# Windowed self-attention and cross-attention followed by a top-2 mixture of experts

A Trainium2 kernel in raw Bass, and a series of changes to it. Each change is traced through the code, then its result is given.

The kernel runs a self-attention and a cross-attention layer over 32 tiles of 128 tokens, then sends each token to two of eight experts and adds the results back. Each engine walks its own generator of steps (`pe_step`, `act_step`, `pool_step`, `dve_step`), and one step c handles several tiles at different stages. `attend` loops over the self steps, interleaves the last six of them with the first six cross steps at each `yield`, and then loops over the cross steps. PE fills PSUM, ScalarE copies and exponentiates, DVE reduces, normalises and adds residuals, and Pool spreads keys over heads and scatters rows through indirect DMA to `sent` and `results`. Semaphores that count finished tiles order the engines, and `v_bank_read` and `v_bank_written` guard a PSUM bank that several results share.

## The inputs

The reference program's inputs, by name, type and shape:

~~~text
x: float32 [32, 128, 128]
ctx_1024: float32 [32, 128, 128]
L0_attn_w_qkv: float32 [384, 128]
L0_attn_w_out: float32 [128, 128]
L0_xattn_Wq: float32 [128, 128]
L0_xattn_bq: float32 [128]
L0_xattn_Wk: float32 [128, 128]
L0_xattn_bk: float32 [128]
L0_xattn_Wv: float32 [128, 128]
L0_xattn_bv: float32 [128]
L0_xattn_Wo: float32 [128, 128]
L0_xattn_bo: float32 [128]
L0_ffn_gate_w: float32 [128, 8]
L0_ffn_w1: float32 [8, 128, 512]
L0_ffn_w2: float32 [8, 512, 128]
~~~

## The kernel

This version passes the check below. Parts that the changes do not touch are left out, as marked.

~~~python
import math
from itertools import zip_longest
import numpy as np
import concourse.bass as bass
from concourse import mybir
P = 128
B = 32
HEADS, HD = 16, 8
BLK = 32
NBLK = P // BLK
G = 4
NG = HEADS // G
WIN = 2 * BLK
CHUNKS = 2 * NG
VD = HD + 1
VROW = G * VD
HALF = NG // 2
SELF_WINDOW, CROSS_WINDOW = 32, 16
SCALE = 1.0 / math.sqrt(HD)
EPS = 1e-5
MASKED = -1e30
E, F, TOPK = 8, 512, 2
FC = F // P
TOKENS = B * P
CAP = TOKENS + P
ROW = P + 4
BLOCKS = (TOKENS * TOPK + E * (P - 1)) // P
U = 8
C_IDENT = 0
C_COS = C_IDENT + P
C_SIN = C_COS + P
C_MASKS = C_SIN + P
C_HEAD = C_MASKS + 4 * WIN
C_BEFORE = C_HEAD + G
C_IOTA = C_BEFORE + P
C_ROWNO = C_IOTA + E
C_REGION = C_ROWNO + 1
C_END = C_REGION + E
BLOCK_ORDER = (0, 2, 1, 3)
# ... lines 40 to 67 left out
def build(nc, x_in, ctxT_in, consts_in, wself_in, wcross_in, cols_in, rows_in, gate_in, w1_in, w2_in, out):
    from contextlib import ExitStack
    F32, BF16, I32, U32 = mybir.dt.float32, mybir.dt.bfloat16, mybir.dt.int32, mybir.dt.uint32
    ALU, ACT, AX = mybir.AluOpType, mybir.ActivationFunctionType, mybir.AxisListType
    ctx = ExitStack()
    with ctx:
        def sb(name, shape, dt=F32):
            return ctx.enter_context(nc.sbuf_tensor(name, shape, dt))
        def pb(name):
            return ctx.enter_context(nc.psum_tensor(name, [P, 512], F32))
        def sem(name):
            return ctx.enter_context(nc.semaphore(name))
        sent = nc.dram_tensor("sent_rows", [(E + 1) * CAP, ROW], F32, kind="Internal").ap()
        results = nc.dram_tensor("expert_results", [TOPK * TOKENS, P], F32, kind="Internal").ap()
# ... lines 82 to 117 left out
        p_scores = ctx.enter_context(nc.psum_tensor("p_scores", [P, HEADS, P], F32))
# ... lines 119 to 161 left out
        CH = 4
# ... lines 163 to 195 left out
        def cv(at, n):
            return consts[:, at:at + n]
        def x_of(n):
            return x[:, bass.ts(n, P)]
        ident = cv(C_IDENT, P)
        def natural(tile):
            return tile.rearrange("p (lo hi k) -> p hi lo k", lo=2, k=BLK)
        def group_cols(tile, g):
            return tile.rearrange("p (r g d) -> p r g d", g=G, d=HD)[:, :, g, :]
        FIRST = -5
        TURN = 4
        LOOP_FROM = (2, 8)
        LAST = (B, B + 5)
        def emit(*steps_at_once):
            for _ in zip_longest(*steps_at_once):
                pass
        def attend(eng, self_step, cross_step):
            def looped(step, first, loop_from, end):
                turns = (B - 5 - loop_from) // TURN
                for c in range(first, loop_from):
                    emit(step(0, c))
                with eng.Fori(0, turns) as h:
                    for c in range(loop_from, loop_from + TURN):
                        emit(step(h, c))
                for c in range(loop_from + TURN * turns, end):
                    emit(step(0, c))
            looped(self_step, FIRST, LOOP_FROM[0], B + FIRST)
            eng.wait_ge(s_w, 16 * 4)
            for c in range(B + FIRST, LAST[0] + 1):
                emit(self_step(0, c), cross_step(0, c - B))
            looped(cross_step, LAST[0] + 1 - B, LOOP_FROM[1], LAST[1] + 1)
        def runs(h, c, lead):
            return not isinstance(h, int) or 0 <= c + lead < B
        def wait(eng, s, value):
            if not isinstance(value, int) or value > 0:
                eng.wait_ge(s, value)
        def plain(eng):
            eng.sem_inc(s_plain, 1)
        POOL_CHUNKS = (2, 5)
        DVE_CHUNKS = tuple(t for t in range(B // CH) if t not in POOL_CHUNKS)
        def add_results(eng, compute, chunks, s_added):
            for m, t in enumerate(chunks):
                part = x[:, t * CH * P:(t + 1) * CH * P].rearrange("p (b d) -> p b d", d=P)
                eng.wait_ge(s_read[t], 16 * TOPK)
                for k in range(TOPK):
                    if k:
                        eng.wait_ge(s_added, TOPK * m + k)
                    compute.tensor_tensor(part, part, back[:, t, k, :, :], ALU.add).then_inc(s_added, 1)
        def send_pads(eng, experts):
            eng.wait_ge(s_pads, 3)
            for e in experts:
                first = eng.value_load(region_end[0:1, e:e + 1], min_val=e * CAP, max_val=(e + 1) * CAP - P)
                eng.dma_start(sent[bass.ds(first, P), :], pad_row[:, :]).then_inc(s_padsent, 16)
        @block.sync
        def _(sp):
# ... lines 251 to 262 left out
            with sp.Fori(1, B // 2) as h:
              for slot in range(2):
                  sp.wait_ge(s_vraw, 2 * h + (B + slot - 1))
                  sp.dma_start(ctxT[:, slot, :], ctxT_in[bass.ds(2 * h + slot, 1)].rearrange("o p t -> (o p) t")).then_inc(s_ctx[slot], 16)
            send_pads(sp, range(E // 2))
# ... lines 268 to 281 left out
        def attention(kind):
# ... lines 283 to 288 left out
            def exists(h, c, lead):
                return not isinstance(h, int) or 0 <= base + c + lead < 2 * B
            def folds_bias(h, c):
                return not own and isinstance(h, int) and c == FIRST
            def pe_step(h, c):
                def at(lead):
                    return TURN * h + (c + lead)
                def count(lead):
                    return TURN * h + (c + lead + base)
                def v_bank_read():
                    if isinstance(h, int) and base + c == B + FIRST + 1:
                        nc.tensor.wait_ge(s_bvo_sb, 1)
                    if exists(h, c, 1):
                        wait(nc.tensor, s_v, count(1) + 1)
                    if exists(h, c, 2):
                        wait(nc.tensor, s_xT, count(2) + 1)
                    if not own and runs(h, c, -3):
                        nc.tensor.wait_ge(s_x3T, at(-3) + 1)
                if runs(h, c, 1):
                    n = count(1)
                    for half in range(2):
                        wait(nc.tensor, s_probs, 2 * n - 1 + half)
                        plain(nc.tensor)
                        for r in range(2 * half, 2 * half + 2):
                            for j in range(NBLK):
                                nc.tensor.matmul(p_scores[j * BLK:(j + 1) * BLK, r * G:(r + 1) * G, 0:WIN],
                                                 ident_bf[r * BLK:(r + 1) * BLK, r * BLK:(r + 1) * BLK],
                                                 masks_bf[r * BLK:(r + 1) * BLK, kind, int(j == 0), :].unsqueeze(1).to_broadcast([BLK, G, WIN]),
                                                 start=True, stop=False, skip_group_check=True)
                    nc.tensor.wait_ge(s_spread, n + 1)
                    plain(nc.tensor)
                    for half in range(2):
                        for r in range(2 * half, 2 * half + 2):
                            for j in range(NBLK):
                                mm = nc.tensor.matmul(p_scores[j * BLK:(j + 1) * BLK, r * G:(r + 1) * G, 0:WIN],
                                                      qk[r * BLK:(r + 1) * BLK, 0, j * BLK:(j + 1) * BLK],
                                                      k_heads[r * BLK:(r + 1) * BLK, :, j * BLK:j * BLK + WIN],
                                                      start=False, stop=False, skip_group_check=True)
                        mm.then_inc(s_scores, 1)
                yield
                if runs(h, c, 2):
# ... lines 330 to 344 left out
                if runs(h, c, -1):
                    n = count(-1)
                    nc.tensor.wait_ge(s_att, n + 1)
                    wait(nc.tensor, s_aT, n)
                    wait(nc.tensor, s_res, n)
                    nc.tensor.transpose(p_attT, att[:, :], ident).then_inc(s_aTraw, 1)
                yield
                if runs(h, c, 0):
                    n = count(0)
                    nc.tensor.wait_ge(s_probs, 2 * n + 1)
                    wait(nc.tensor, s_pT, 2 * n)
                    turn_probs(0).then_inc(s_pTraw, 1)
                yield
                if runs(h, c, 1):
# ... lines 359 to 371 left out
                if runs(h, c, -1):
                    nc.tensor.matmul(p_proj, attT[:, :], wo, start=True, stop=True).then_inc(s_proj, 1)
                yield
                if runs(h, c, 0):
                    n = count(0)
                    nc.tensor.wait_ge(s_probs, 2 * n + 2)
                    nc.tensor.wait_ge(s_pT, 2 * n + 1)
                    turn_probs(1).then_inc(s_pTraw, 1)
                yield
                if runs(h, c, 2):
                    v_bank_read()
                    src = xnT[:, (c + 2) % 2, :] if own else ctxT[:, (c + 2) % 2, :]
                    for b in range(NBLK):
                        pos = b if own else BLOCK_ORDER.index(b)
                        for g in range(G):
                            mm = nc.tensor.matmul(p_v[g * BLK:(g + 1) * BLK, b * BLK:(b + 1) * BLK],
                                                  src[:, pos * BLK:(pos + 1) * BLK], group_cols(wv, g), start=True, stop=True)
                    mm.then_inc(s_vraw, 1)
                if not own and runs(h, c, -2):
                    n = at(-2)
# ... lines 392 to 397 left out
                    nc.tensor.wait_ge(s_xn, n + 1)
                    nc.tensor.transpose(p_xT, xn[:, (c + 3) % 2, :], ident).then_inc(s_xTraw, 1)
                if folds_bias(h, c):
                    v_bank_read()
                    nc.tensor.matmul(p_bvo, bvcol[:, 0:1].to_broadcast([P, P]), wo, start=True, stop=True).then_inc(s_bvo, 1)
                yield
                if runs(h, c, 0):
                    n = count(0)
                    slot = c % 4
                    nc.tensor.wait_ge(s_v, n + 1)
                    wait(nc.tensor, s_att, n)
                    wait(nc.tensor, s_res, n)
                    if not own:
                        route_bank(nc.tensor, h, c)
                    for r in range(NG):
                        if r % HALF == 0:
                            nc.tensor.wait_ge(s_pT, 2 * n + 1 + r // HALF)
                        for ks in range(2):
                            for j in range(NBLK):
                                mm = nc.tensor.matmul(p_att[j * BLK:(j + 1) * BLK, r * VROW:(r + 1) * VROW],
                                                      probsT[:, 4 * (r // HALF) + 2 * ks + r % HALF, j * BLK:(j + 1) * BLK],
                                                      values[:, slot, j + ks, r, :, :],
                                                      start=(ks == 0), stop=(ks == 1), skip_group_check=True)
                    mm.then_inc(s_attraw, 1)
            def turn_probs(half):
                for i in range(CHUNKS // 2):
                    ks, r = i // 2, i % 2
                    mm = nc.tensor.transpose(p_probsT[:, i * P:(i + 1) * P],
                                             probs[:, half, ks, r * G:(r + 1) * G, :].rearrange("p g k -> p (g k)"), ident)
                return mm
            def act_step(h, c):
                def at(lead):
                    return TURN * h + (c + lead)
                def count(lead):
                    return TURN * h + (c + lead + base)
                def v_bank_written():
                    if isinstance(h, int) and base + c == B + FIRST:
                        nc.scalar.wait_ge(s_bvo, 1)
                    if exists(h, c, 2):
                        wait(nc.scalar, s_vraw, count(2) + 1)
                    if exists(h, c, 3):
                        wait(nc.scalar, s_xTraw, count(3) + 1)
                    if not own and runs(h, c, -2):
                        nc.scalar.wait_ge(s_x3Traw, at(-2) + 1)
                def copy_probsT(half):
                    n = count(0)
                    nc.scalar.wait_ge(s_pTraw, 2 * n + 1 + half)
                    nc.scalar.copy(probsT[:, 4 * half:4 * half + 4, :],
                                   p_probsT[:, :].rearrange("p (m q) -> p m q", q=P)).then_inc(s_pT, 1)
                def exponent(half):
                    n = count(1)
                    nc.scalar.wait_ge(s_shifted, 2 * n + 1 + half)
                    wait(nc.scalar, s_pTraw, 2 * n - 1 + half)
                    nc.scalar.activation(probs[:, half, :, :, :].rearrange("p s h k -> p h s k"),
                                         p_scores[:, half * 8:half * 8 + 8, 0:WIN].rearrange("p h (s k) -> p h s k", s=2),
                                         ACT.Exp, scale=SCALE).then_inc(s_probs, 1)
                if not own and runs(h, c, 2):
                    n = count(2)
                    nc.scalar.wait_ge(s_qkraw, n + 1)
                    wait(nc.scalar, s_spread, n)
                    wait(nc.scalar, s_scores, 2 * n)
                    nc.scalar.activation(qk[:, 1, :], p_qk[:, P:2 * P], ACT.Identity, bias=cols[:, 1:2])
                    nc.scalar.activation(qk[:, 0, :], p_qk[:, 0:P], ACT.Identity, bias=cols[:, 0:1]).then_inc(s_qk, 1)
                yield
                if runs(h, c, -1):
                    n = count(-1)
                    nc.scalar.wait_ge(s_aTraw, n + 1)
                    wait(nc.scalar, s_proj, n)
                    nc.scalar.copy(attT[:, :], p_attT).then_inc(s_aT, 1)
                yield
                if runs(h, c, 0):
                    wait(nc.scalar, s_attraw, count(0))
                    copy_probsT(0)
                yield
                if runs(h, c, 1):
                    exponent(0)
                yield
                if runs(h, c, 0):
                    copy_probsT(1)
                yield
                if runs(h, c, 1):
                    exponent(1)
                yield
                if runs(h, c, 3):
                    n = count(3)
                    v_bank_written()
                    wait(nc.scalar, s_vraw, n - 1)
                    nc.scalar.copy(xnT[:, (c + 3) % 2, :], p_xT).then_inc(s_xT, 1)
                if not own and runs(h, c, -2):
                    v_bank_written()
                    wait(nc.scalar, s_gate, at(-2))
                    nc.scalar.copy(x3T[:, :], p_x3T).then_inc(s_x3T, 1)
                if runs(h, c, 2):
                    n = count(2)
                    slot = (c + 2) % 4
                    v_bank_written()
                    wait(nc.scalar, s_attraw, n - 3)
                    if n_is_first(n):
                        nc.scalar.wait_ge(s_zero, 6)
                    for g in range(G):
                        lo = g * BLK
                        a = nc.scalar.copy(values[lo:lo + BLK, slot, 1:, :, g, 0:HD],
                                           p_v[lo:lo + BLK, :].rearrange("p (b r d) -> p b r d", b=NBLK, d=HD))
                    a.then_inc(s_v, 1)
                if folds_bias(h, c):
                    v_bank_written()
                    nc.scalar.copy(bv_out[:, :], p_bvo).then_inc(s_bvo_sb, 1)
                if not own:
                    fill_rows(h, c)
                    ratio_act(h, c)
            def pool_step(h, c):
                def count(lead):
                    return TURN * h + (c + lead + base)
                if folds_bias(h, c):
                    nc.gpsimd.wait_ge(s_bvo_sb, 1)
                    nc.gpsimd.tensor_tensor(rows[:, P:2 * P], rows[:, P:2 * P], bv_out[:, :], ALU.add).then_inc(s_bias, 1)
                    nc.gpsimd.wait_ge(s_bias, 1)
                if runs(h, c, 2):
                    n = count(2)
                    nc.gpsimd.wait_ge(s_qk, n + 1)
                    wait(nc.gpsimd, s_scores, 2 * n)
                    nc.gpsimd.tensor_tensor(k_heads[:, :, BLK:], qk[:, 1:2, :].to_broadcast([P, G, P]),
                                            cv(C_HEAD, G).unsqueeze(2).to_broadcast([P, G, P]), ALU.mult).then_inc(s_spread, 1)
                if not own and (not isinstance(h, int) or c <= B):
                    route_pool(h, c, [c - 6])
                yield
                if not own and runs(h, c, 4):
                    nc.gpsimd.wait_ge(s_xn, count(4) + 1)
                    nc.gpsimd.tensor_tensor(x_of(TURN * h + (c + 4)), x_of(TURN * h + (c + 4)), rows[:, P:2 * P], ALU.add).then_inc(s_bo, 1)
                yield
                if runs(h, c, 5) or (not own and runs(h, c, -1)):
# ... lines 529 to 535 left out
                    nc.gpsimd.tensor_tensor(var_eps[:, 0:both], mean_var[:, 0:both, 1:2].squeeze(2),
                                            eps[:, 0:1].to_broadcast([P, both]), ALU.add).then_inc(s_ve, 1)
                    nc.gpsimd.wait_ge(s_ve, n + 1)
                    nc.gpsimd.tensor_tensor(rstd[:, 0:both], var_eps[:, 0:both], minus_half[:, 0:1].to_broadcast([P, both]), ALU.pow).then_inc(s_rstd, 1)
                if not own and isinstance(h, int) and c >= B and c % 2 == 0:
                    route_pool(h, c, [c - 5] if c == B else [c - 6, c - 5])
            def add_result(h, c):
                if runs(h, c, -1):
                    n = TURN * h + (c - 1 + base)
                    nc.vector.wait_ge(s_proj, n + 1)
                    if not own:
                        nc.vector.wait_ge(s_bo, n - base + 1)
                    nc.vector.tensor_tensor(x_of(TURN * h + (c - 1)), x_of(TURN * h + (c - 1)), p_proj, ALU.add).then_inc(s_res, 1)
            def normalise(h, c):
                norm_now, norm3_now = runs(h, c, 4), not own and runs(h, c, -2)
                if norm_now or norm3_now:
# ... lines 552 to 554 left out
                    if norm_now:
                        wait(nc.vector, s_xTraw, n - 1)
                        nc.vector.tensor_scalar(xn[:, c % 2, :], x_of(TURN * h + (c + 4)), mean_var[:, 0, 0:1], rstd[:, 0:1],
                                                    ALU.subtract, ALU.mult).then_inc(s_xn, 1)
                    if norm3_now:
                        wait(nc.vector, s_rows, TURN * h + (c - 5))
                        nc.vector.tensor_scalar(xn3[:, (c - 2) % 4, :], x_of(TURN * h + (c - 2)), mean_var[:, 1, 0:1], rstd[:, 1:2],
                                                    ALU.subtract, ALU.mult).then_inc(s_xn3, 1)
            def turn_qk(h, c):
                if not runs(h, c, 2):
                    return
                n = TURN * h + (c + 2 + base)
                nc.vector.wait_ge(s_qkraw, n + 1)
                wait(nc.vector, s_spread, n)
                wait(nc.vector, s_scores, 2 * n)
                pq = p_qk[:, :].rearrange("p (t f k) -> p t f k", t=2, f=2)
                nc.vector.tensor_tensor(turned_cos[:, :, :], pq[:, 0], cv(C_COS, P).unsqueeze(1).to_broadcast([P, 2, P]), ALU.mult)
                nc.vector.tensor_tensor(turned_sin[:, :, :], pq[:, 1], cv(C_SIN, P).unsqueeze(1).to_broadcast([P, 2, P]), ALU.mult).then_inc(s_rot, 1)
                nc.vector.wait_ge(s_rot, n + 1)
                nc.vector.tensor_tensor(qk[:, :, :], turned_cos[:, :, :], turned_sin[:, :, :], ALU.add).then_inc(s_qk, 1)
            def dve_step(h, c):
                def at(lead):
                    return TURN * h + (c + lead)
                def count(lead):
                    return TURN * h + (c + lead + base)
                if runs(h, c, 1):
                    n = count(1)
                    for half in range(2):
                        nc.vector.wait_ge(s_scores, 2 * n + 1 + half)
                        wait(nc.vector, s_shifted, 2 * n - 1 + half)
                        nc.vector.tensor_reduce(shift[:, half * 8:half * 8 + 8], p_scores[:, half * 8:half * 8 + 8, 0:WIN],
                                                AX.X, ALU.max).then_inc(s_max, 1)
                yield
                if own:
                    turn_qk(h, c)
                add_result(h, c)
                normalise(h, c)
                if not own:
                    route_dve_bank(h, c)
                    route_dve(h, c)
                yield
                if runs(h, c, 5) or (not own and runs(h, c, -1)):
                    n = count(5)
                    wait(nc.vector, s_rstd, n)
                    if runs(h, c, 5):
                        if own and isinstance(h, int) and c == -1:
                            nc.vector.wait_ge(s_x[1], 64)
                        plain(nc.vector)
                        nc.vector.bn_stats(stats[:, 0, :], x_of(at(5))).then_inc(s_stats, 1)
                    if not own and runs(h, c, -1):
                        nc.vector.wait_ge(s_res, count(-1) + 1)
                        plain(nc.vector)
                        nc.vector.bn_stats(stats[:, 1, :], x_of(at(-1))).then_inc(s_st3, 1)
                    if runs(h, c, 5):
                        nc.vector.wait_ge(s_stats, n + 1)
                        plain(nc.vector)
                        a = nc.vector.bn_aggr(mean_var[:, 0, :], stats[:, 0, :])
                    if not own and runs(h, c, -1):
                        nc.vector.wait_ge(s_st3, at(-1) + 1)
                        plain(nc.vector)
                        a = nc.vector.bn_aggr(mean_var[:, 1, :], stats[:, 1, :])
                    a.then_inc(s_mv, 1)
                yield
                if runs(h, c, 0):
                    n = count(0)
                    nc.vector.wait_ge(s_attraw, n + 1)
                    heads = p_att.rearrange("p (h v) -> p h v", v=VD)
                    nc.vector.reciprocal(inv_sum[:, :, :], heads[:, :, HD:VD]).then_inc(s_inv, 1)
                    nc.vector.wait_ge(s_inv, n + 1)
                    wait(nc.vector, s_aTraw, n)
                    nc.vector.tensor_tensor(att[:, :].rearrange("p (h d) -> p h d", d=HD), heads[:, :, 0:HD],
                                            inv_sum[:, :, :].to_broadcast([P, HEADS, HD]), ALU.mult).then_inc(s_att, 1)
            return pe_step, act_step, pool_step, dve_step
        def n_is_first(n):
            return isinstance(n, int) and n == 0
        CHOOSE_STEPS, PLACE_STEPS = 6, 8
        def choosing(h, c):
            if c % 2 == 0 and runs(h, c, -4):
                return True, TURN // 2 * h + (c - 4) // 2
            return False, None
        def placing(h, c):
            if c % 2 == 1 and runs(h, c, -5):
                return True, TURN // 2 * h + (c - 5) // 2
            return False, None
        def route_pe(h, c):
            n = TURN * h + (c - 3)
            if runs(h, c, -3):
# ... lines 642 to 648 left out
                t = (c - 3) % 2
                nc.tensor.matmul(p_logits[:, t * E:(t + 1) * E], x3T[:, :], gate[:, :], start=True, stop=True).then_inc(s_gate, 1)
            now, pair = placing(h, c)
            if now:
# ... lines 653 to 660 left out
        def route_bank(eng, h, c):
            now, pair = choosing(h, c)
            if now:
                eng.wait_ge(s_choose, CHOOSE_STEPS * pair + 1)
            now, pair = placing(h, c)
            if now:
                eng.wait_ge(s_begun, pair + 1)
        def route_act(h, c):
            if runs(h, c, -2):
                n = TURN * h + (c - 2)
                nc.scalar.wait_ge(s_x3Traw, n + 1)
                wait(nc.scalar, s_gate, n)
                nc.scalar.copy(x3T[:, :], p_x3T).then_inc(s_x3T, 1)
        def fill_rows(h, c):
            if runs(h, c, -4):
                n = TURN * h + (c - 4)
                t = c % 4
                if not isinstance(h, int) or c - 4 >= 4:
                    nc.scalar.wait_ge(s_sent[t], 32 * h + 32 * ((c - 4) // 4))
                nc.scalar.wait_ge(s_xn3, n + 1)
                nc.scalar.copy(row[:, t, :, 0:P], xn3[:, t:t + 1, :].to_broadcast([P, TOPK, P])).then_inc(s_rows, 1)
        def ratio_act(h, c):
            now, pair = choosing(h, c)
            if now:
                nc.scalar.wait_ge(s_choose, CHOOSE_STEPS * pair + 3)
                wait(nc.scalar, s_place, PLACE_STEPS * pair - PLACE_STEPS + 4)
                for t in range(2):
                    a = nc.scalar.activation(ratio[:, t, :], top[:, t, 0:1], ACT.Exp, bias=top[:, t, 1:2], scale=-1.0)
                a.then_inc(s_ratio, 1)
        def route_pool(h, c, tiles):
            for tile in tiles:
                if isinstance(h, int) and not 0 <= tile < B:
                    continue
                t = tile % 4
                nc.gpsimd.wait_ge(s_slot, TURN // 2 * h + tile // 2 + 1)
                nc.gpsimd.wait_ge(s_rows, TURN * h + tile + 1)
                plain(nc.gpsimd)
                for k in range(TOPK):
                    nc.gpsimd.indirect_dma_start(out=sent, out_offset=bass.IndirectOffsetOnAxis(ap=slot_u[:, t, k:k + 1], axis=0),
                                                 in_=row[:, t, k, :], in_offset=None).then_inc(s_sent[t], 16)
        def route_dve_bank(h, c):
            V = nc.vector
            now, pair = choosing(h, c)
            if now:
                V.wait_ge(s_gate, 2 * pair + 2)
                V.tensor_copy(logits[:, :, :], p_logits.rearrange("p (t e) -> p t e", t=2)).then_inc(s_choose, 1)
            now, pair = placing(h, c)
            if now:
                V.wait_ge(s_placed, pair + 1)
                wait(V, s_begun, pair)
                V.tensor_tensor(place[:, :, :], begin[:, :].unsqueeze(1).to_broadcast([P, 2 * TOPK, E]),
                                p_place[:, 0:2 * TOPK * E].rearrange("p (g e) -> p g e", e=E), ALU.add).then_inc(s_place, 1)
                V.wait_ge(s_place, PLACE_STEPS * pair + 1)
                V.tensor_tensor(begin[:, :], begin[:, :], p_total, ALU.add).then_inc(s_begun, 1)
        def route_dve(h, c):
            V = nc.vector
            now, pair = choosing(h, c)
            if now:
                def done(op):
                    op.then_inc(s_choose, 1)
                def needs(j):
                    V.wait_ge(s_choose, CHOOSE_STEPS * pair + j)
# ... lines 723 to 739 left out
            if now:
                def done(op):
                    op.then_inc(s_place, 1)
                def needs(j):
                    V.wait_ge(s_place, PLACE_STEPS * pair + j)
# ... lines 745 to 752 left out
                needs(3)
                done(V.tensor_tensor(row[:, half, 1, P:P + 1], row[:, half, 0, P:P + 1], ratio[:, :, :], ALU.mult))
                needs(1)
                V.wait_ge(s_onehot, pair + 1)
                done(V.tensor_tensor(mine[:, :, :], place[:, :, :], onehot[:, 0:2 * TOPK, :], ALU.mult))
                done(V.tensor_copy(row[:, half, :, P + 1:P + 2].squeeze(3), result_no[:, :, :]))
                needs(5)
                done(V.tensor_reduce(slot_f[:, :], mine[:, :, :], AX.X, ALU.add))
                needs(6)
                done(V.tensor_scalar(result_no[:, :, :], result_no[:, :, :], float(2 * P), None, ALU.add))
                needs(8)
                V.tensor_copy(slot_u[:, half, :].rearrange("p t k -> p (t k)"), slot_f[:, :]).then_inc(s_slot, 1)
        def route_table():
            V = nc.vector
            count = [0]
            def chain(op):
                op.then_inc(s_table, 1)
                count[0] += 1
                V.wait_ge(s_table, count[0])
            taken = begin[:, :]
            V.wait_ge(s_begun, B // 2)
            V.tensor_copy(region_end[:, :], taken).then_inc(s_pads, 1)
            chain(V.tensor_tensor(nblocks[:, :], taken, cv(C_REGION, E), ALU.subtract))
            chain(V.tensor_scalar(count_i[:, :], nblocks[:, :], float(P - 1), None, ALU.add))
            chain(V.tensor_scalar(nblocks_i[:, :], count_i[:, :], 7, None, ALU.arith_shift_right))
            chain(V.tensor_copy(ends[:, 0, :], nblocks_i[:, :]))
            for s_, step in enumerate((1, 2, 4)):
                V.tensor_copy(ends[:, s_ + 1, 0:step], ends[:, s_, 0:step])
                chain(V.tensor_tensor(ends[:, s_ + 1, step:E], ends[:, s_, step:E], ends[:, s_, 0:E - step], ALU.add))
            chain(V.tensor_scalar(skip[:, :], ends[:, 0, :], -float(P), float(CAP), ALU.mult, ALU.add))
            number = consts[:, C_ROWNO:C_ROWNO + 1]
            chain(V.tensor_tensor(past[:, 0, :], number.to_broadcast([P, E]), ends[:, 3, :], ALU.is_ge))
            V.tensor_tensor(past[:, 1, :], past[:, 0, :], skip[:, :], ALU.mult).then_inc(s_table, 1)
            count[0] += 1
            V.wait_ge(s_table, count[0])
            chain(V.tensor_reduce(block_sum[:, :], past[:, :, :], AX.X, ALU.add))
            V.tensor_scalar(block_f[:, 0:1], block_sum[:, 0:1], float(E - 1), float(F), ALU.min, ALU.mult).then_inc(s_table, 1)
            count[0] += 1
            chain(V.scalar_tensor_tensor(out=block_f[:, 1:2], in0=number, scalar=float(P), in1=block_sum[:, 1:2], op0=ALU.mult, op1=ALU.add))
            V.tensor_scalar(block_f[:, 1:2], block_f[:, 1:2], float(E * CAP), None, ALU.min).then_inc(s_block, 1)
            V.wait_ge(s_blockT, 1)
            V.tensor_copy(block_tab[0:1, :, :], p_block[0:1, :].rearrange("p (w b) -> p w b", w=2)[:, :, 0:BLOCKS]).then_inc(s_tab, 1)
        def table_pe():
            nc.tensor.wait_ge(s_block, 1)
            for which in range(2):
                mm = nc.tensor.matmul(p_block[0:1, which * P:(which + 1) * P], block_f[:, which:which + 1], ident, start=True, stop=True)
            mm.then_inc(s_blockT, 1)
        LEAD = 6
        def expert_steps(eng, step):
            loop_from = U + 1
            turns = (BLOCKS - LEAD - loop_from) // U
            cols = {}
            for c in range(-2, loop_from):
                step(0, c, cols)
            with eng.Fori(0, turns) as h:
                cols = {}
                for c in range(loop_from, loop_from + U):
                    step(h, c, cols)
            cols = {}
            for c in range(loop_from + U * turns, BLOCKS + 1):
                step(0, c, cols)
        def block_there(h, c, lead):
            return not isinstance(h, int) or 0 <= c + lead < BLOCKS
        def table_at(which, i):
            return block_tab[0:1, which, bass.ds(i, 1)]
# ... lines 818 to 841 left out
        def first_row(i):
            return nc.scalar.value_load(table_at(1, i), min_val=0, max_val=E * CAP)
        def read_rows(h, c, lead, first=None):
            slot = (c + lead) % U
            n = U * h + (c + lead)
            if not isinstance(h, int) or c + lead >= U:
                nc.scalar.wait_ge(s_y, n + 1 - U)
            if first is None:
                first = first_row(n)
            nc.scalar.dma_start(got[:, slot, :], sent[bass.ds(first, P), :]).then_inc(s_got[slot], 16)
# ... lines 852 to 874 left out
        def expert_dve(h, c, cols):
            n = U * h + c
            def col(lead):
                if c + lead not in cols:
                    cols[c + lead] = nc.vector.value_load(table_at(0, n + lead), min_val=0, max_val=(E - 1) * F)
                return cols[c + lead]
            if block_there(h, c, 2):
                at = col(2)
                wait(nc.vector, s_up, n + 1)
                nc.vector.tensor_copy(w1_now[:, c % 2, :], w1[:, bass.ds(at, F)]).then_inc(s_w1_now, 1)
            if block_there(h, c, -1):
                slot = (c - 1) % U
# ... lines 887 to 890 left out
                nc.vector.tensor_copy(result_at[:, slot:slot + 1], got[:, slot, P + 1:P + 2])
                nc.vector.tensor_scalar(weighted[:, slot, :], p_y[(c - 1) % 2], got[:, slot, P:P + 1], None, ALU.mult).then_inc(s_y, 1)
            if block_there(h, c, 1):
                at = col(1)
                wait(nc.vector, s_down, n)
                nc.vector.tensor_copy(w2_now[:, (c + 1) % 2, :], w2[:, bass.ds(at, F)]).then_inc(s_w2_now, 1)
        def expert_pool(h, c, _):
            n = U * h + c
            if block_there(h, c, -1):
                slot = (c - 1) % U
                nc.gpsimd.wait_ge(s_y, n)
                plain(nc.gpsimd)
                nc.gpsimd.indirect_dma_start(out=results, out_offset=bass.IndirectOffsetOnAxis(ap=result_at[:, slot:slot + 1], axis=0),
                                             in_=weighted[:, slot, :], in_offset=None,
                                             bounds_check=TOPK * TOKENS - 1, oob_is_err=False).then_inc(s_back[slot], 16)
        kinds = [attention(0), attention(1)]
        @block.tensor
        def _(pe):
            pe.wait_ge(s_consts, 16)
            pe.wait_ge(s_wself, 16)
            pe.wait_ge(s_const, 8)
            pe.wait_ge(s_zero, 10)
            attend(pe, kinds[0][0], kinds[1][0])
            pe.wait_ge(s_slot, B // 2)
            table_pe()
            expert_steps(pe, expert_pe)
        @block.scalar
        def _(act):
            act.dma_start(consts[:, :], consts_in).then_inc(s_consts, 16)
            act.dma_start(rows[:, :], rows_in.partition_broadcast(P)).then_inc(s_rows_w, 16)
            act.dma_start(wcross[:, :], wcross_in).then_inc(s_w, 16)
            act.dma_start(cols[:, :], cols_in).then_inc(s_w, 16)
            act.dma_start(bvcol[:, :], rows_in[0:P].rearrange("(p o) -> p o", o=1)).then_inc(s_w, 16)
            act.dma_start(gate[:, :], gate_in).then_inc(s_w, 16)
            attend(act, kinds[0][1], kinds[1][1])
            nc.scalar.activation(hidden[0:1, 0, 0:1], eps[0:1, 0:1], ACT.Gelu)
            send_pads(act, range(E // 2, E))
            act.wait_ge(s_tab, 1)
            expert_steps(act, expert_act)
        @block.gpsimd
        def _(pool):
            nc.gpsimd.memset(k_heads[:, :, :], 0.0).then_inc(s_zero, 1)
            pool.wait_ge(s_consts, 16)
            pool.wait_ge(s_const, 8)
            pool.wait_ge(s_zero, 6)
            pool.wait_ge(s_rows_w, 16)
            for g in range(G):
                lo = g * BLK
                nc.gpsimd.tensor_scalar(values[lo:lo + BLK, :, 0, :, g, 0:HD],
                                        group_cols(rows[lo:lo + BLK, 0:P], g).unsqueeze(1).to_broadcast([BLK, 4, NG, HD]),
                                        -1.0, None, ALU.mult).then_inc(s_zero, 1)
            pool.wait_ge(s_zero, 10)
            attend(pool, kinds[0][2], kinds[1][2])
            expert_steps(pool, expert_pool)
            add_results(pool, nc.gpsimd, POOL_CHUNKS, s_sum_pool)
        @block.vector
        def _(dve):
            nc.vector.memset(eps[:, :], EPS).then_inc(s_const, 1)
            nc.vector.memset(minus_half[:, :], -0.5).then_inc(s_const, 1)
            nc.vector.memset(ones_bf[:, :], 1.0).then_inc(s_const, 1)
            nc.vector.memset(onehot[:, 2 * TOPK:, :], 0.0).then_inc(s_const, 1)
            nc.vector.memset(values[:, :, :, :, :, :], 0.0).then_inc(s_zero, 1)
            dve.wait_ge(s_zero, 2)
            every = values[:, :, :, :, :, :].rearrange("p s b r g v -> p (s b r) g v")
            for g in range(G):
                nc.vector.memset(every[g * BLK:(g + 1) * BLK, :, g, HD:VD], 1.0).then_inc(s_zero, 1)
            nc.vector.memset(mean_var[:, :, :], 1.0)
            nc.vector.memset(row[:, :, :, P + 2:ROW], 0.0)
            nc.vector.memset(pad_row[:, :], 0.0).then_inc(s_pads, 1)
            dve.wait_ge(s_consts, 16)
            nc.vector.tensor_copy(ident_bf[:, :], ident).then_inc(s_const, 1)
            nc.vector.tensor_scalar(minus_ident_bf[:, :], ident, -1.0, None, ALU.mult).then_inc(s_const, 1)
            nc.vector.tensor_copy(masks_bf[:, :, :, :].rearrange("p n f k -> p (n f k)"), cv(C_MASKS, 4 * WIN)).then_inc(s_const, 1)
            nc.vector.tensor_copy(before_bf[:, :], cv(C_BEFORE, P)).then_inc(s_const, 1)
            nc.vector.tensor_copy(begin[:, :], cv(C_REGION, E)).then_inc(s_const, 1)
            rowno = consts[:, C_ROWNO:C_ROWNO + 1]
            for t in range(2):
                for k in range(TOPK):
                    nc.vector.tensor_scalar(result_no[:, t, k:k + 1], rowno, float(k * TOKENS + t * P), None, ALU.add).then_inc(s_const, 1)
            dve.wait_ge(s_pads, 1)
            nc.vector.tensor_scalar(pad_row[:, P + 1:P + 2], rowno, float(TOPK * TOKENS), None, ALU.add).then_inc(s_pads, 1)
            dve.wait_ge(s_const, 13)
            dve.wait_ge(s_x[0], 16)
            attend(dve, kinds[0][3], kinds[1][3])
            route_table()
            dve.wait_ge(s_moe_w, 32)
            dve.wait_ge(s_tab, 1)
            expert_steps(dve, expert_dve)
# ... lines 979 to 998 left out
def kernel(**inputs):
    import concourse.bacc as _bacc
    from concourse.bass_utils import run_bass_kernel_spmd as _run
    nc = _bacc.Bacc("TRN2", target_bir_lowering=False, num_devices=1)
    arrays = laid_out(inputs)
    args = [nc.dram_tensor(n, a.shape, mybir.dt.from_np(a.dtype), kind="ExternalInput").ap() for n, a in arrays.items()]
    out = nc.dram_tensor("out", (B, P, P), mybir.dt.float32, kind="ExternalOutput").ap()
    build(nc, *args, out)
    r = _run(nc, [arrays], core_ids=[0])
    return r.results[0]["out"]
~~~

## The check

Each version is built for the chip and then run in the instruction-level simulator with its race detector on. The run must end, and the outputs must be finite and agree with the reference within bounds. A version can fail by a data race (a PSUM bank conflict among them), a semaphore race, a deadlock, NaN or inf, wrong values, a read of memory that it has not written, or a refusal by the build. The simulator fills memory that was never written with NaN and refuses most reads of bytes that still belong to an earlier tile.

## Change 1, to the kernel above

~~~diff
--- before.py
+++ after.py
@@ -296,8 +296,6 @@
                 def count(lead):
                     return TURN * h + (c + lead + base)
                 def v_bank_read():
-                    if isinstance(h, int) and base + c == B + FIRST + 1:
-                        nc.tensor.wait_ge(s_bvo_sb, 1)
                     if exists(h, c, 1):
                         wait(nc.tensor, s_v, count(1) + 1)
                     if exists(h, c, 2):
@@ -308,7 +306,6 @@
                     n = count(1)
                     for half in range(2):
                         wait(nc.tensor, s_probs, 2 * n - 1 + half)
-                        plain(nc.tensor)
                         for r in range(2 * half, 2 * half + 2):
                             for j in range(NBLK):
                                 nc.tensor.matmul(p_scores[j * BLK:(j + 1) * BLK, r * G:(r + 1) * G, 0:WIN],
@@ -316,7 +313,6 @@
                                                  masks_bf[r * BLK:(r + 1) * BLK, kind, int(j == 0), :].unsqueeze(1).to_broadcast([BLK, G, WIN]),
                                                  start=True, stop=False, skip_group_check=True)
                     nc.tensor.wait_ge(s_spread, n + 1)
-                    plain(nc.tensor)
                     for half in range(2):
                         for r in range(2 * half, 2 * half + 2):
                             for j in range(NBLK):
@@ -431,8 +427,6 @@
                 def count(lead):
                     return TURN * h + (c + lead + base)
                 def v_bank_written():
-                    if isinstance(h, int) and base + c == B + FIRST:
-                        nc.scalar.wait_ge(s_bvo, 1)
                     if exists(h, c, 2):
                         wait(nc.scalar, s_vraw, count(2) + 1)
                     if exists(h, c, 3):
@@ -501,6 +495,7 @@
                     a.then_inc(s_v, 1)
                 if folds_bias(h, c):
                     v_bank_written()
+                    nc.scalar.wait_ge(s_bvo, 1)
                     nc.scalar.copy(bv_out[:, :], p_bvo).then_inc(s_bvo_sb, 1)
                 if not own:
                     fill_rows(h, c)
@@ -584,7 +579,6 @@
                         wait(nc.vector, s_shifted, 2 * n - 1 + half)
                         nc.vector.tensor_reduce(shift[:, half * 8:half * 8 + 8], p_scores[:, half * 8:half * 8 + 8, 0:WIN],
                                                 AX.X, ALU.max).then_inc(s_max, 1)
-                yield
                 if own:
                     turn_qk(h, c)
                 add_result(h, c)
@@ -939,7 +933,6 @@
                 nc.gpsimd.tensor_scalar(values[lo:lo + BLK, :, 0, :, g, 0:HD],
                                         group_cols(rows[lo:lo + BLK, 0:P], g).unsqueeze(1).to_broadcast([BLK, 4, NG, HD]),
                                         -1.0, None, ALU.mult).then_inc(s_zero, 1)
-            pool.wait_ge(s_zero, 10)
             attend(pool, kinds[0][2], kinds[1][2])
             expert_steps(pool, expert_pool)
             add_results(pool, nc.gpsimd, POOL_CHUNKS, s_sum_pool)
~~~

The change drops the `s_bvo_sb` wait, two `plain(nc.tensor)` calls, a `yield` in `dve_step` and Pool's `s_zero` wait for 10, and moves the `s_bvo` wait to just before the `bv_out` copy. Two things are to be checked: whether PE and ScalarE accesses to the bank of `p_bvo` stay ordered, and whether DVE's order where `self_step` and `cross_step` overlap leaves no cycle of waits.

In step c = 27, `self_step(0, 27)` beside `cross_step(0, -5)`, PE transposes into `p_xT`, raising `s_xTraw` to 31, then writes `p_bvo`. ScalarE's `p_xT` copy waits for no more than `s_vraw` 30 and `s_xTraw` 31, so it can overlap that write in one bank: a second fault. The lost `yield` changes DVE's order only among interleaved steps, from c = 27 on. Pool breaks earlier.

`s_zero` reaches 6 from the `k_heads` memset and five DVE memsets; Pool's four `tensor_scalar` calls make it 10. Without `pool.wait_ge(s_zero, 10)`, Pool goes on to the `var_eps` addition of c = -5. Its input `mean_var` comes from DVE, which has waited for `s_zero` only up to 2.

The check deals an instruction's partitions to the Q7 cores 16 at a time, counted from its first partition. The call for g = 1 starts at partition 32, so core 0 reads `rows` on partitions 32 to 47; in the 128-partition addition these are core 2's. The Trainium skill's GPSIMD Engine Reference states that a core starts the next instruction once its own share is done. Core 2 can read them while core 0 still does, which the check counts as a data race even though both only read.

Verdict: it fails with a data race.

Result: the version failed with a data race.

~~~text
RaceCondition: Serialization hazard (Pool instruction with Q7 core 0 reading SBUF partitions 32-47 then Pool instruction with Q7 core 2 reading SBUF partitions 32-47): the earlier instruction is Pool instruction #8 and engine Pool is only synchronized with Pool instructions through #5 when the current instruction issues; two Q7 cores both reading, or both writing, the same 16 SBUF partitions at the same time can corrupt data and hang the Pool engine (seen on trn2 hardware). Make the Pool engine wait for the earlier instruction's completion before it issues the current one.
Earlier instruction:
[cut]
~~~

## Change 2, to the kernel above

~~~diff
--- before.py
+++ after.py
@@ -431,8 +431,6 @@
                 def count(lead):
                     return TURN * h + (c + lead + base)
                 def v_bank_written():
-                    if isinstance(h, int) and base + c == B + FIRST:
-                        nc.scalar.wait_ge(s_bvo, 1)
                     if exists(h, c, 2):
                         wait(nc.scalar, s_vraw, count(2) + 1)
                     if exists(h, c, 3):
~~~

The change removes from `v_bank_written` the wait on `s_bvo` that applied when `base + c == B + FIRST`. Two things are to be checked: whether ScalarE's other reads in that step, of `p_xT` and `p_v`, stay apart from PE's write of `p_bvo` in their bank, and whether the copy into `bv_out` is ordered after the matmul that writes `p_bvo`.

`emit` interleaves `self_step(0, 27)` with `cross_step(0, -5)`. On PE, self's part comes first: the `p_v` matmuls bring `s_vraw` to 30, and the transpose into `p_xT` brings `s_xTraw` to 31. Cross's part then issues the `p_bvo` matmul after waiting for `s_v` 29 and `s_xT` 30, which ScalarE raised in step 26.

In step 27 `v_bank_written` is left with waits for `s_vraw` 30 and `s_xTraw` 31 before ScalarE copies `p_xT` into `xnT`. Both counts come from PE instructions ahead of the `p_bvo` matmul, and PE's waits do not reach this copy. Read and write can therefore meet in one bank, on all 128 partitions, which the Trainium skill's PSUM page calls a collision even for disjoint columns.

The copy into `bv_out` has the same two waits and none on `s_bvo`, so it may read `p_bvo` before the matmul has written it. This second fault is met later, since ScalarE issues self's `p_xT` copy before cross's `bv_out` copy.

Verdict: it fails with a data race.

Result: the version failed with a data race.

~~~text
PsumBankConflict: PSUM bank conflict (core 0): Activation READ(p_v_bank) and the earlier PE WRITE(p_v_bank) both use PSUM bank 6, partitions 0-31, and nothing orders them: the earlier instruction is PE instruction #2818 and engine Activation is only synchronized with PE instructions through #2817. Two engines may not access one 2048-byte PSUM bank within the same 32-partition quadrant at the same time, reads included and whether or not their bytes overlap (here partitions 0-127 on PE and 0-127 on Activation): the bank is one single-ported RAM per partition and the hardware does not arbitrate. On trn2 the NEFF runs to completion and NRT reports TRAINIUM_NC_ERROR_TYPE_PSUM_COLLISION (NRT_EXEC_COMPLETED_WITH_ERR, code 1004), a colliding read can return corrupted data and a colliding Activation or DVE write is mostly dropped; measured for every pairing of a PE write, an Activation read or write and a DVE read or write in one block, clean across quadrants and across banks. Order the two with a semaphore wait, or put them on different banks. (neuron-cc's scheduler fences such pairs, in a pass concourse does not run; Tile serializes the accesses to each PSUM bank.)
[cut]
~~~

## Change 3, to the kernel above

~~~diff
--- before.py
+++ after.py
@@ -404,8 +404,8 @@
                 if runs(h, c, 0):
                     n = count(0)
                     slot = c % 4
-                    nc.tensor.wait_ge(s_v, n + 1)
-                    wait(nc.tensor, s_att, n)
+                    if not runs(h, c, 2):
+                        nc.tensor.wait_ge(s_v, n + 1)
                     wait(nc.tensor, s_res, n)
                     if not own:
                         route_bank(nc.tensor, h, c)
@@ -447,15 +447,12 @@
                 def exponent(half):
                     n = count(1)
                     nc.scalar.wait_ge(s_shifted, 2 * n + 1 + half)
-                    wait(nc.scalar, s_pTraw, 2 * n - 1 + half)
                     nc.scalar.activation(probs[:, half, :, :, :].rearrange("p s h k -> p h s k"),
                                          p_scores[:, half * 8:half * 8 + 8, 0:WIN].rearrange("p h (s k) -> p h s k", s=2),
                                          ACT.Exp, scale=SCALE).then_inc(s_probs, 1)
                 if not own and runs(h, c, 2):
                     n = count(2)
                     nc.scalar.wait_ge(s_qkraw, n + 1)
-                    wait(nc.scalar, s_spread, n)
-                    wait(nc.scalar, s_scores, 2 * n)
                     nc.scalar.activation(qk[:, 1, :], p_qk[:, P:2 * P], ACT.Identity, bias=cols[:, 1:2])
                     nc.scalar.activation(qk[:, 0, :], p_qk[:, 0:P], ACT.Identity, bias=cols[:, 0:1]).then_inc(s_qk, 1)
                 yield
~~~

The change makes PE's late `s_v` wait conditional and removes PE's `s_att` wait, the `s_pTraw` wait in `exponent` and ScalarE's `s_spread` and `s_scores` waits before writing `qk`. Two things are to be checked: whether `s_qkraw` implies that every read of the previous `qk` has finished, and whether earlier waits in each step order the writes of `probs` and `p_att` after their last reads.

Call n the tile whose `qk` ScalarE writes in step c, `count(2)`. The `qk` of tile n - 1 is read by Pool's `k_heads` product, which raises `s_spread` to n, and by PE's score matmuls. PE waits for that `s_spread` and issues those matmuls before the first `yield` of step c; the block under `if runs(h, c, 2):`, which serves `p_qk`, comes after. PE matmuls complete in program order, as the Trainium skill's TensorE page states, so `s_qkraw` at n + 1 finds both reads finished.

`exponent(half)` for tile m overwrites `probs` that `turn_probs(half)` read for m - 1. One segment earlier in the same step, `copy_probsT(half)` waits for `s_pTraw` 2(m - 1) + 1 + half, exactly the removed value; for tile 32, self's step 31 supplies it.

Before PE writes `p_att` for tile m, its transpose of `att` in the same step has waited for `s_att` m, so DVE's reads for m - 1 are over. Where `runs(h, c, 2)` holds, `v_bank_read` has waited for `s_v` m + 2, more than m + 1.

Verdict: it passes the check.

Result: the version passed the check.

## Change 4, to the kernel above

~~~diff
--- before.py
+++ after.py
@@ -621,7 +621,6 @@
                     heads = p_att.rearrange("p (h v) -> p h v", v=VD)
                     nc.vector.reciprocal(inv_sum[:, :, :], heads[:, :, HD:VD]).then_inc(s_inv, 1)
                     nc.vector.wait_ge(s_inv, n + 1)
-                    wait(nc.vector, s_aTraw, n)
                     nc.vector.tensor_tensor(att[:, :].rearrange("p (h d) -> p h d", d=HD), heads[:, :, 0:HD],
                                             inv_sum[:, :, :].to_broadcast([P, HEADS, HD]), ALU.mult).then_inc(s_att, 1)
             return pe_step, act_step, pool_step, dve_step
@@ -759,7 +758,7 @@
                 needs(5)
                 done(V.tensor_reduce(slot_f[:, :], mine[:, :, :], AX.X, ALU.add))
                 needs(6)
-                done(V.tensor_scalar(result_no[:, :, :], result_no[:, :, :], float(2 * P), None, ALU.add))
+                done(V.tensor_scalar(result_no[:, :, :], result_no[:, :, :], float(2 * TOPK), None, ALU.add))
                 needs(8)
                 V.tensor_copy(slot_u[:, half, :].rearrange("p t k -> p (t k)"), slot_f[:, :]).then_inc(s_slot, 1)
         def route_table():
@@ -966,7 +965,7 @@
             rowno = consts[:, C_ROWNO:C_ROWNO + 1]
             for t in range(2):
                 for k in range(TOPK):
-                    nc.vector.tensor_scalar(result_no[:, t, k:k + 1], rowno, float(k * TOKENS + t * P), None, ALU.add).then_inc(s_const, 1)
+                    nc.vector.tensor_scalar(result_no[:, t, k:k + 1], rowno, float(B * TOPK), float(t * TOPK + k), ALU.mult, ALU.add).then_inc(s_const, 1)
             dve.wait_ge(s_pads, 1)
             nc.vector.tensor_scalar(pad_row[:, P + 1:P + 2], rowno, float(TOPK * TOKENS), None, ALU.add).then_inc(s_pads, 1)
             dve.wait_ge(s_const, 13)
~~~

The change drops DVE's `s_aTraw` wait before it writes `att`, and renumbers `result_no` so that a token's row in `results` is partition-major, with a per-pair increment of `2 * TOPK`. Two things are to be checked: whether `s_attraw` implies that PE's transpose of the previous `att` is finished, and whether the loads from `results` into `back` expect the row order that `result_no` gives.

PE writes `p_att` for tile n in the last segment of a step; its transpose of `att` for tile n - 1 stands earlier in that step, under `if runs(h, c, -1):`. DVE waits for `s_attraw` n + 1 before it writes `att`. A transpose is a matmul, and PE's matmuls complete in program order, so the old `att` has been read.

`result_no` gave choice k of the token at partition p the row 4096k + 128·tile + p. It now gives 64p + 2·tile + k, since `B * TOPK` is 64 and each pair of tiles adds 4. Rows 0 to 8191 are still each named once, but the diff changes no load into `back`, and those loads served the old order.

`add_results` adds `back[:, t, k, :, :]` to the same partition and tile of `x`. For tile 1, partition 0, the old rows are 128 and 4224. They now hold results of tile 0, partitions 2 and 66. Only 64 of 8192 rows keep their meaning, so the output is wrong.

Verdict: it gives wrong values.

Result: the version gave wrong values.

~~~text
output 0 (32, 128, 128): relative error 5.042e-02 (under 2e-2 is asked for); farthest at (27, 42, 57): -0.5582966804504395 for -0.805112361907959
~~~
